# A change to a kernel

A Trainium2 kernel in Tile. Each change is traced through the code before it is run; then its result is given, and at the end why.

## The inputs

From the reference program:

~~~python
kernel_name = 'mk_seq_preln_d1_jaxref_r8_99ad74'
_drawn_inputs = setup_inputs
def setup_inputs(seed: int=0):
    np.random.seed(seed)
    _w = jnp.asarray
    def _L0_attn_setup():
        import jax, jax.numpy as jnp
        import numpy as np
        import math
        HIDDEN = 512
        NUM_HEADS = 32
        HEAD_DIM = HIDDEN // NUM_HEADS
        SCALE = 1.0 / HEAD_DIM
        def _alibi_slopes(n_heads: int) -> np.ndarray:
            cp2 = 2 ** math.floor(math.log2(n_heads))
            base = 2 ** (-2 ** (-(math.log2(cp2) - 3)))
            slopes = base ** np.arange(1, cp2 + 1, dtype=np.float32)
            if cp2 != n_heads:
                extra_base = 2 ** (-2 ** (-(math.log2(2 * cp2) - 3)))
                n_rem = min(cp2, n_heads - cp2)
                extra = extra_base ** np.arange(1, 1 + 2 * n_rem, 2, dtype=np.float32)
                slopes = np.concatenate([slopes, extra])
            return slopes.astype(np.float32)
        key = jax.random.key(seed)
        k1, k2, k3, k4, k5 = jax.random.split(key, 5)
        B, S = (2, 256)
        return {'hidden_states': jax.random.normal(k1, (B, S, HIDDEN), dtype=jnp.float32), 'w_attn': jax.random.normal(k2, (HIDDEN, 3 * HIDDEN), dtype=jnp.float32) * 0.02, 'b_attn': jnp.zeros((3 * HIDDEN,), dtype=jnp.float32), 'w_proj': jax.random.normal(k3, (HIDDEN, HIDDEN), dtype=jnp.float32) * 0.02, 'b_proj': jnp.zeros((HIDDEN,), dtype=jnp.float32)}
    _L0_attn_in = _L0_attn_setup()
    def _L0_ffn_setup():
        import jax, jax.numpy as jnp
        import numpy as np
        HIDDEN = 512
        INTER = 1376
        key = jax.random.key(seed)
        k0, k1, k2, k3 = jax.random.split(key, 4)
        scale_h = 1.0 / np.sqrt(HIDDEN)
        scale_i = 1.0 / np.sqrt(INTER)
        return {'x': jax.random.normal(k0, (4, 32, HIDDEN), dtype=jnp.float32), 'w_gate': jax.random.normal(k1, (INTER, HIDDEN), dtype=jnp.float32) * scale_h, 'w_up': jax.random.normal(k2, (INTER, HIDDEN), dtype=jnp.float32) * scale_h, 'w_down': jax.random.normal(k3, (HIDDEN, INTER), dtype=jnp.float32) * scale_i}
    _L0_ffn_in = _L0_ffn_setup()
    _d = {'L0_attn_hidden_states': _L0_attn_in['hidden_states'], 'L0_attn_w_attn': _L0_attn_in['w_attn'], 'L0_attn_b_attn': _L0_attn_in['b_attn'], 'L0_attn_w_proj': _L0_attn_in['w_proj'], 'L0_attn_b_proj': _L0_attn_in['b_proj'], 'L0_ffn_w_gate': _L0_ffn_in['w_gate'], 'L0_ffn_w_up': _L0_ffn_in['w_up'], 'L0_ffn_w_down': _L0_ffn_in['w_down']}
    _x0 = _d['L0_attn_hidden_states']
    _d['L0_attn_hidden_states'] = jax.random.normal(jax.random.fold_in(jax.random.key(seed), 1), (4, 512, 512), dtype=_x0.dtype)
    del _x0
    return _d
def setup_inputs(seed=0):
    import zlib
    import numpy as np
    out = dict(_drawn_inputs(seed))
    spreads = {'L0_attn_b_attn': (0.0, 0.1), 'L0_attn_b_proj': (0.0, 0.1)}
    factors = {}
    for name, (base, spread) in spreads.items():
        noise = np.random.default_rng([zlib.crc32(name.encode()), seed]).standard_normal(out[name].shape)
        drawn = base * np.exp(spread * noise) if base else spread * noise
        out[name] = jnp.asarray(drawn.astype(out[name].dtype))
    for name, factor in factors.items():
        out[name] = (out[name] * factor).astype(out[name].dtype)
    return out
~~~

## The kernel

This version passes the check below. Lines that stand in the diff are not repeated here, as marked.

~~~python
from contextlib import ExitStack
import numpy as np
import concourse.bass as bass
import concourse.tile as tile
from concourse import mybir
from concourse.masks import make_identity
from concourse._compat import with_exitstack
F32 = mybir.dt.float32
FR = mybir.dt.float32r
BF = mybir.dt.bfloat16
AF = mybir.ActivationFunctionType
ALU = mybir.AluOpType
PSUM = bass.MemoryType.PSUM
DRAM = bass.MemoryType.DRAM
B, S, HID, H, D = 4, 512, 512, 32, 16
INTER = 1376
NIT = 11
EPS = 1e-5
SCALE = 1.0 / D
NT = S // 128
# ... lines 21 to 85 stand in the diff
            act.copy(hi, raw)
# ... lines 87 to 275 stand in the diff
        sp.dma_start(lc, u3[:, 16, :].rearrange("h (a q) -> h a q", a=16))
        rc = ph1.tile([128, 32], F32, tag="rc", bufs=2, name="rc")
        dve.reciprocal(rc, lc)
        rd = dr.tile([8, S], F32, tag="rd", bufs=2, name="rd")
        sp.dma_start(rd.rearrange("h (a q) -> (h a) q", a=16), rc)
# ... lines 281 to 398 stand in the diff
    return hi.astype(np.float32), (a.astype(np.float64) - hi).astype(np.float32)
def _constants():
    slopes = (np.float64(2.0 ** (-(2.0 ** -2))) ** np.arange(1, H + 1, dtype=np.float32)).astype(np.float32)
    hi, lo = _parts(slopes)
    pos = np.arange(S, dtype=np.float32) - 256.0
    c = np.zeros((4, 2, 2, 12, 2, 2, S), np.float32)
    at = np.arange(S) // 64
    for h in range(H):
        r = c[h // 8, h % 8 // 4, h % 2, :, h % 4 // 2]
        r[0, 0], r[0, 1] = hi[h], pos
        r[1, 0], r[1, 1] = -pos, hi[h]
        r[2, 0], r[2, 1] = lo[h], pos
        r[3, 0], r[3, 1] = -pos, lo[h]
        for n in range(1, 8):
            r[3 + n, 0], r[3 + n, 1] = at == n - 1, FAR * (at >= n)
        r[11, 1] = 1.0
    mask = np.zeros((128, S), np.float32)
    mask[:, S - 128 :] = np.where(np.arange(128)[None] > np.arange(128)[:, None], -1e30, 0.0)
    return c.reshape(4, 2, 2, 12, 4 * S), mask
def kernel(**inputs):
    import concourse.bacc as bacc
    from concourse.bass_utils import run_bass_kernel_spmd
    a = {n.split("_", 2)[2] if n.startswith("L0_attn") else n[3:]: np.asarray(v) for n, v in inputs.items()}
    x = a["hidden_states"].reshape(B * S, HID)
    w = a["w_attn"]
    wqk = w[:, : 2 * HID].reshape(NK, 128, 2, 4, 4, 2, D).transpose(3, 1, 0, 2, 5, 6, 4).reshape(4, 128, NK, 256)
    bqk = a["b_attn"][: 2 * HID].reshape(2, 4, 4, 2, D).transpose(3, 4, 2, 0, 1).reshape(128, 8)
    wg, wu = a["ffn_w_gate"].T, a["ffn_w_up"].T
    gu = np.stack([wg, wu]).reshape(2, NK, 128, INTER)
    wgu = gu[..., : 10 * 128].reshape(2, NK, 128, 10, 128).transpose(3, 2, 0, 1, 4).reshape(10, 128, 2 * NK, 128)
    wgul = gu[..., 10 * 128 :].transpose(2, 0, 1, 3).reshape(128, 2 * NK, INTER - 1280)
    cst, mask = _constants()
    arrays = {
        "x": x, "wqk": wqk, "wv": w[:, 2 * HID :], "bqk": bqk, "bv": a["b_attn"][None, 2 * HID :], "wp": a["w_proj"],
        "bp": a["b_proj"][None], "wgu": wgu, "wgul": wgul, "wd": a["ffn_w_down"].T, "cst": cst, "mask": mask,
    }
    arrays = {f"in_{n}": np.ascontiguousarray(v) for n, v in arrays.items()}
# ... lines 436 to 442 stand in the diff
~~~

## The check

Each version is built for the chip and then run in the instruction-level simulator with its race detector on. The run must end, and the outputs must be finite and agree with the reference within bounds. A version can fail by a data race, a semaphore race, a deadlock, NaN or inf, wrong values, a read of memory that it has not written, or a refusal by the build. The simulator fills memory that was never written with NaN and refuses most reads of bytes that still belong to an earlier tile. Tile gives a tile its slot at its first write; tiles of one tag take their slots in the order in which the code first writes them, while other ready work may be reordered; a deadlock over slots is found when the kernel is built.

## Change 1, to the kernel above

~~~diff
--- before.py
+++ after.py
@@ -21,65 +21,69 @@
 NK = HID // 128
 KA, KB = 52, 60
 FAR = -30000.0
+PRM = dict(av0=7.0, av1=10.8, av2=12.8, boff=0.3, mx=11.2, ld=10.25, ffn=311.0, ffs=10.0, pj3=331.0, h15=323.6, nb=5.0,
+           t4=11, xb=9, P=8)
 def f(ap):
     return ap.bitcast(F32)
 @with_exitstack
 def block_kernel(ctx, tc, x, wqk, wv, bqk, bv, wp, bp, wgu, wgul, wd, cst, mask, out):
     nc = tc.nc
-    pe, act, dve, pool, sp = nc.tensor, nc.scalar, nc.vector, nc.gpsimd, nc.sync
+    act, dve, pool, sp = nc.scalar, nc.vector, nc.gpsimd, nc.sync
+    def matmul(*args, **kw):
+        tc.keep_in_program_order(nc.tensor.matmul(*args, **kw))
+    def transpose(*args):
+        tc.keep_in_program_order(nc.tensor.transpose(*args))
     cp = ctx.enter_context(tc.tile_pool(name="cst", bufs=1))
     wb = ctx.enter_context(tc.tile_pool(name="wb", bufs=1))
     com = ctx.enter_context(tc.tile_pool(name="com", bufs=1))
     dr = ctx.enter_context(tc.tile_pool(name="dr", bufs=1, space=DRAM))
     ps = ctx.enter_context(tc.tile_pool(name="ps", bufs=1, space=PSUM))
-    def bank(tag, bufs):
-        return ps.tile([128, 512], F32, tag=tag, bufs=bufs, name=tag)
-    def b_mm():
-        return bank("mm", 2)
-    def b_sb():
-        return bank("sb", 3)
-    def b_pa():
-        return bank("pa", 2)
-    def b_av():
-        return bank("av", 1)
+    def bank():
+        return ps.tile([128, 512], F32, tag="bank", bufs=8, name="bank")
     ident = cp.tile([128, 128], F32, name="ident")
     make_identity(nc, ident)
     nhalf = cp.tile([128, NT], F32, name="nhalf")
     pool.memset(nhalf, -0.5)
-    def layer_norm(src, b, xnT):
-        xs = []
-        mv = com.tile([128, NT, 2], F32, tag="mv", bufs=2, name="mv")
-        for t in range(NT):
-            xt = com.tile([128, HID], F32, tag="x", bufs=4, name="xt")
+    def norm_steps(src, b, xs):
+        box = {}
+        def stats(t):
+            if t == 0:
+                box["mv"] = com.tile([128, NT, 2], F32, tag="mv", bufs=2, name="mv")
+            xt = com.tile([128, HID], F32, tag="x", bufs=PRM["xb"], name="xt")
             sp.dma_start(xt, src[b * S + t * 128 : b * S + (t + 1) * 128, :])
             st = com.tile([128, 6], F32, tag="bst", bufs=2, name="st")
             dve.bn_stats(st, xt)
-            dve.bn_aggr(mv[:, t, :], st)
+            dve.bn_aggr(box["mv"][:, t, :], st)
             xs.append(xt)
-        ve = com.tile([128, NT], F32, tag="ve", bufs=2, name="ve")
-        pool.tensor_scalar(ve, mv[:, :, 1], EPS, None, ALU.add)
-        r0 = com.tile([128, NT], F32, tag="r0", bufs=2, name="r0")
-        pool.tensor_tensor(r0, ve, nhalf, ALU.pow)
-        r1 = com.tile([128, NT], F32, tag="r1", bufs=2, name="r1")
-        dve.tensor_tensor(r1, r0, r0, ALU.mult)
-        dve.tensor_tensor(r1, r1, ve, ALU.mult)
-        dve.tensor_scalar(r1, r1, -0.5, 1.5, ALU.mult, ALU.add)
-        dve.tensor_tensor(r1, r1, r0, ALU.mult)
-        for t in range(NT):
-            dve.tensor_scalar(xs[t], xs[t], mv[:, t, 0:1], r1[:, t : t + 1], ALU.subtract, ALU.mult)
-        for k in range(NK):
-            p = b_mm()
+        def scale():
+            ve = com.tile([128, NT], F32, tag="ve", bufs=2, name="ve")
+            pool.tensor_scalar(ve, box["mv"][:, :, 1], EPS, None, ALU.add)
+            r0 = com.tile([128, NT], F32, tag="r0", bufs=2, name="r0")
+            pool.tensor_tensor(r0, ve, nhalf, ALU.pow)
+            r1 = com.tile([128, NT], F32, tag="r1", bufs=2, name="r1")
+            dve.tensor_tensor(r1, r0, r0, ALU.mult)
+            dve.tensor_tensor(r1, r1, ve, ALU.mult)
+            dve.tensor_scalar(r1, r1, -0.5, 1.5, ALU.mult, ALU.add)
+            dve.tensor_tensor(r1, r1, r0, ALU.mult)
+            box["r1"] = r1
+        def apply(t):
+            mv = box["mv"]
+            dve.tensor_scalar(xs[t], xs[t], mv[:, t, 0:1], box["r1"][:, t : t + 1], ALU.subtract, ALU.mult)
+        return [(stats, t) for t in range(NT)] + [(scale,)] + [(apply, t) for t in range(NT)]
+    def transposed(xs, xnT, ks=range(NK)):
+        for k in ks:
+            p = bank()
             for t in range(NT):
-                pe.transpose(p[:, t * 128 : (t + 1) * 128], xs[t][:, k * 128 : (k + 1) * 128], ident)
+                transpose(p[:, t * 128 : (t + 1) * 128], xs[t][:, k * 128 : (k + 1) * 128], ident)
             act.copy(xnT[k][:, 0, :], p)
             dve.tensor_tensor(xnT[k][:, 1, :], p, f(xnT[k][:, 0, :]), ALU.subtract)
     def xnT_tiles(pl):
-        return [pl.tile([128, 2, S], FR, tag="xnT", bufs=4, name="xnT") for _ in range(NK)]
+        return [pl.tile([128, 2, S], FR, tag="t4", bufs=PRM["t4"], name="xnT") for _ in range(NK)]
     def mm3(p, pairs):
         n = 0
         for (wh, wl), (xh, xl) in pairs:
             for a, c in ((wh, xh), (wh, xl), (wl, xh)):
-                pe.matmul(p, a, c, start=(n == 0), stop=(n == 3 * len(pairs) - 1))
+                matmul(p, a, c, start=(n == 0), stop=(n == 3 * len(pairs) - 1))
                 n += 1
     def split(hi, lo, raw, eng="dve"):
         if eng == "act":
@@ -87,189 +91,225 @@
         else:
             dve.tensor_copy(hi, raw)
         dve.tensor_tensor(lo, raw, f(hi), ALU.subtract)
-    def raw_tile(shape, src):
-        r = com.tile([128, 1024], F32, tag="raw", bufs=1, name="raw")
-        n = int(np.prod(shape[1:]))
-        v = r[: shape[0], :n]
-        if len(shape) == 3:
-            v = v.rearrange("p (a c) -> p a c", a=shape[1])
-        elif len(shape) == 4:
-            v = v.rearrange("p (a b c) -> p a b c", a=shape[1], b=shape[2])
+    def raw_tile(src):
+        p, n = src.shape[0], int(np.prod(src.shape[1:]))
+        r = com.tile([128, 512], F32, tag="x", bufs=PRM["xb"], name="raw")
+        v = r[:p, :n]
+        if len(src.shape) == 3:
+            v = v.rearrange("p (a c) -> p a c", a=src.shape[1])
         sp.dma_start(v, src)
         return v
     def load_wqk(hg):
         w = wb.tile([128, 2, NK, 256], FR, tag=f"w{hg}", name="wqk_t")
-        r = raw_tile([128, NK, 256], wqk[hg])
-        hq, hk = w[:, 0, :, 0:128], w[:, 0, :, 128:256]
-        dve.tensor_scalar(hq, r[:, :, 0:128], SCALE, None, ALU.mult)
-        dve.scalar_tensor_tensor(w[:, 1, :, 0:128], r[:, :, 0:128], SCALE, f(hq), ALU.mult, ALU.subtract)
-        act.copy(hk, r[:, :, 128:256])
-        dve.tensor_tensor(w[:, 1, :, 128:256], r[:, :, 128:256], f(hk), ALU.subtract)
+        for n in range(2):
+            k = slice(2 * n, 2 * n + 2)
+            r = raw_tile(wqk[hg, :, k, :])
+            hq, hk = w[:, 0, k, 0:128], w[:, 0, k, 128:256]
+            dve.tensor_scalar(hq, r[:, :, 0:128], SCALE, None, ALU.mult)
+            dve.scalar_tensor_tensor(w[:, 1, k, 0:128], r[:, :, 0:128], SCALE, f(hq), ALU.mult, ALU.subtract)
+            act.copy(hk, r[:, :, 128:256])
+            dve.tensor_tensor(w[:, 1, k, 128:256], r[:, :, 128:256], f(hk), ALU.subtract)
         return w
     def load_rows(src, k2, tag):
         w = wb.tile([128, 2, 2, 512], FR, tag=tag, name="wrow_t")
-        r = raw_tile([128, 2, 512], src[k2 * 256 : k2 * 256 + 256, :].rearrange("(k p) c -> p k c", p=128))
-        split(w[:, 0], w[:, 1], r, "act")
+        for n in range(2):
+            r0 = k2 * 256 + n * 128
+            split(w[:, 0, n], w[:, 1, n], raw_tile(src[r0 : r0 + 128, :]), "act")
         return w
     W = [None] * 4
-    xnT = xnT_tiles(com)
-    layer_norm(x, 0, xnT)
+    Wv = [None, None]
+    Wp = [None, None]
+    xnTs = {0: xnT_tiles(com)}
+    xs0 = []
+    for fn, *args in norm_steps(x, 0, xs0):
+        fn(*args)
+    W[0] = load_wqk(0)
     bq_t = cp.tile([128, 8], F32, name="bq_t")
     sp.dma_start(bq_t, bqk)
     dve.tensor_scalar(bq_t[:, 0:4], bq_t[:, 0:4], SCALE, None, ALU.mult)
-    W[0] = load_wqk(0)
     cd = dr.tile([4, 2, 2, 12, 4 * S], FR, name="cd")
     for hg in range(4):
         pool.dma_start(cd[hg], cst[hg])
-    W[1] = load_wqk(1)
-    mask_t = cp.tile([128, S], F32, name="mask_t")
-    sp.dma_start(mask_t, mask)
-    bp_t = cp.tile([128, HID], F32, name="bp_t")
-    sp.dma_start(bp_t, bp[0:1, :].broadcast_to((128, HID)))
     x1d = dr.tile([B * S, HID], F32, name="x1d")
     p1 = ExitStack()
     ph1 = p1.enter_context(tc.tile_pool(name="ph1", bufs=1))
+    mask_t = cp.tile([128, S], F32, name="mask_t")
     bv_t = ph1.tile([128, HID], F32, name="bv_t")
-    sp.dma_start(bv_t, bv[0:1, :].broadcast_to((128, HID)))
-    Wv = [None, None]
-    Wp = [None, None]
-    def qk_proj(hg, xnT):
-        cs = []
-        for qk in range(2):
-            c = com.tile([128, 2, S], FR, tag="hl", bufs=3, name="c")
-            p = b_mm()
-            m = slice(qk * 128, qk * 128 + 128)
-            mm3(p, [((W[hg][:, 0, k, m], W[hg][:, 1, k, m]), (xnT[k][:, 0, :], xnT[k][:, 1, :])) for k in range(NK)])
+    bp_t = cp.tile([128, HID], F32, name="bp_t")
+    events = []
+    def at(t, fn, *args):
+        events.append((t, len(events), fn, args))
+    def spread(t0, t1, steps):
+        for n, (fn, *args) in enumerate(steps):
+            at(t0 + (n + 0.5) * (t1 - t0) / len(steps), fn, *args)
+    def mm3_steps(get_p, pairs, done):
+        todo = [(a, c) for (w, x2) in pairs for a, c in ((w(0), x2(0)), (w(0), x2(1)), (w(1), x2(0)))]
+        box = {}
+        def one(n):
+            if n == 0:
+                box["p"] = get_p()
+            a, c = todo[n]
+            matmul(box["p"], a(), c(), start=(n == 0), stop=(n == len(todo) - 1))
+            if n == len(todo) - 1:
+                done(box["p"])
+        return [(one, n) for n in range(len(todo))]
+    qds = {}
+    stacks = {}
+    vals = {}
+    aTs = {}
+    uds = {}
+    def qk_steps(u, qk):
+        b, hg = divmod(u, 4)
+        m = slice(qk * 128, qk * 128 + 128)
+        def w(k):
+            return lambda h: (lambda: W[hg][:, h, k, m])
+        def xx(k):
+            return lambda h: (lambda: xnTs[b][k][:, h, :])
+        def done(p):
+            c = com.tile([128, 2, S], FR, tag="t4", bufs=PRM["t4"], name="c")
             bias = bq_t[:, qk * 4 + hg : qk * 4 + hg + 1]
             act.activation(c[:, 0, :], p, AF.Identity, bias=bias)
             dve.scalar_tensor_tensor(c[:, 1, :], p, bias, f(c[:, 0, :]), ALU.add, ALU.subtract)
-            cs.append(c)
-        return cs
-    def stacks_of(hg, cs):
-        qd = dr.tile([3, 128, 2, S], F32, tag="qd", bufs=3, name="qd")
-        rows = qd.rearrange("n p q c -> p n q c")
-        for qk, his, lo in ((0, slice(0, 2), 2), (1, slice(0, 3, 2), 1)):
-            sp.dma_start(rows[:, his, qk, :], f(cs[qk])[:, 0:1, :].broadcast_to((128, 2, S)))
-            sp.dma_start(rows[:, lo, qk, :], f(cs[qk])[:, 1, :])
-        src = qd.rearrange("n (a d s l) q c -> n a s d (l q c)", a=2, d=D, s=2)
-        sts = []
-        for s in range(2):
-            st = ph1.tile([128, 2, 2, S], FR, tag="st", bufs=4, name="st")
-            sf = f(st).rearrange("p l q c -> p (l q c)")
-            for a in range(2):
-                for n in range(3):
-                    sp.dma_start(sf[64 * a + 16 * n : 64 * a + 16 * n + 16, :], src[n, a, s])
-                sp.dma_start(sf[64 * a + 48 : 64 * a + 60, :], f(cd[hg, s, a]))
-            sts.append(st)
-        return sts
-    def v_proj(xnT):
-        vs = []
-        for t in range(NT):
+            if qk == 0:
+                qds[u] = dr.tile([3, 128, 2, S], F32, tag="qd", bufs=3, name="qd")
+            rows = qds[u].rearrange("n p q c -> p n q c")
+            his, lo = ((slice(0, 2), 2), (slice(0, 3, 2), 1))[qk]
+            sp.dma_start(rows[:, his, qk, :], f(c)[:, 0:1, :].broadcast_to((128, 2, S)))
+            sp.dma_start(rows[:, lo, qk, :], f(c)[:, 1, :])
+        return mm3_steps(bank, [(w(k), xx(k)) for k in range(NK)], done)
+    def v_steps(b, t):
+        c = slice(t * 128, t * 128 + 128)
+        def w(k):
+            return lambda h: (lambda: xnTs[b][k][:, h, c])
+        def xx(k):
+            return lambda h: (lambda: Wv[k // 2][:, h, k % 2, :])
+        def done(p):
             v = ph1.tile([128, 33, 17], F32, tag="v", bufs=6, name="v")
             pool.memset(v[:, :, 16:17], 1.0)
             pool.memset(v[:, 32, 0:16], 0.0)
-            p = b_mm()
-            c = slice(t * 128, t * 128 + 128)
-            mm3(p, [((xnT[k][:, 0, c], xnT[k][:, 1, c]), (Wv[k // 2][:, 0, k % 2, :], Wv[k // 2][:, 1, k % 2, :])) for k in range(NK)])
             dve.tensor_tensor(
                 v[:, 0:32, 0:16],
                 p.rearrange("p (h d) -> p h d", d=16),
                 bv_t.rearrange("p (h d) -> p h d", d=16),
                 ALU.add,
             )
-            vs.append(v.rearrange("p h d -> p (h d)"))
-        return vs
-    def pass_a(st):
-        M = ph1.tile([128, 16], F32, tag="M", bufs=2, name="M")
-        junk = ph1.tile([128, S], BF, tag="junk", bufs=1, name="junk")
+            vals[b, t] = v.rearrange("p h d -> p (h d)")
+        return mm3_steps(bank, [(w(k), xx(k)) for k in range(NK)], done)
+    def proj_steps(b, t):
+        c = slice(t * 128, t * 128 + 128)
+        def w(k):
+            return lambda h: (lambda: aTs[4 * b + k][:, h, c])
+        def xx(k):
+            return lambda h: (lambda: Wp[k // 2][:, h, k % 2, :])
+        def done(p):
+            r0 = b * S + t * 128
+            xr = com.tile([128, HID], F32, tag="x", bufs=PRM["xb"], name="xr")
+            sp.dma_start(xr, x[r0 : r0 + 128, :])
+            pool.tensor_tensor(xr, xr, bp_t, ALU.add)
+            dve.tensor_tensor(xr, p, xr, ALU.add)
+            sp.dma_start(x1d[r0 : r0 + 128, :], xr)
+        return mm3_steps(bank, [(w(k), xx(k)) for k in range(4)], done)
+    def load_stack(su):
+        u, s = divmod(su, 2)
+        src = qds[u].rearrange("n (a d s l) q c -> n a s d (l q c)", a=2, d=D, s=2)
+        st = ph1.tile([128, 2, 2, S], FR, tag="st", bufs=4, name="st")
+        sf = f(st).rearrange("p l q c -> p (l q c)")
+        for a in range(2):
+            for n in range(3):
+                sp.dma_start(sf[64 * a + 16 * n : 64 * a + 16 * n + 16, :], src[n, a, s])
+            sp.dma_start(sf[64 * a + 48 : 64 * a + 60, :], f(cd[u % 4, s, a]))
+        stacks[su] = st
+    def pass_a(su, t0):
+        box = {}
         def scores(p, c0, c, i):
             l, r0 = c // 2, 64 * (c % 2)
-            n = 128 * (i + 1)
-            pe.matmul(
+            st, n = stacks[su], 128 * (i + 1)
+            matmul(
                 p[:, c0 : c0 + n], st[r0 : r0 + KA, l, 0, 128 * i : 128 * i + 128], st[r0 : r0 + KA, l, 1, 0:n],
                 start=True, stop=True,
             )
         def top(p, c0, c, i):
             n = 128 * (i + 1)
             dve.tensor_tensor_reduce(
-                junk[:, :n], p[:, c0 : c0 + n], mask_t[:, S - n :], 1.0, -3.0e38, ALU.add, ALU.max,
-                M[:, 4 * c + i : 4 * c + i + 1],
+                box["junk"][:, :n], p[:, c0 : c0 + n], mask_t[:, S - n :], 1.0, -3.0e38, ALU.add, ALU.max,
+                box["M"][:, 4 * c + i : 4 * c + i + 1],
             )
+        def fill(parts):
+            if not box:
+                box["M"] = ph1.tile([128, 16], F32, tag="M", bufs=2, name="M")
+                box["junk"] = ph1.tile([128, S], BF, tag="junk", bufs=1, name="junk")
+            p = bank()
+            for part in parts:
+                scores(p, *part)
+            for part in parts:
+                top(p, *part)
+        fills = []
         for c in range(4):
-            p = b_pa()
-            scores(p, 0, c, 3)
-            top(p, 0, c, 3)
-            p = b_pa()
-            scores(p, 0, c, 2)
-            scores(p, 384, c, 0)
-            top(p, 0, c, 2)
-            top(p, 384, c, 0)
-        for a in range(2):
-            p = b_pa()
-            for c in (a, a + 2):
-                scores(p, 128 * (c - a), c, 1)
-            for c in (a, a + 2):
-                top(p, 128 * (c - a), c, 1)
-        p = b_pa()
-        pe.transpose(p[0:16, 0:128], M, ident)
-        mt = ph1.tile([16, 128], FR, tag="mt", bufs=2, name="mt")
-        act.activation(mt, p[0:16, 0:128], AF.Copy, scale=-1.0)
-        for l in range(2):
-            sp.dma_start(
-                f(st)[KB - 1 : 128 : 64, l, 0, :].rearrange("a (i q) -> a i q", i=4),
-                f(mt)[8 * l : 8 * l + 8, :],
-            )
-    def pass_b(st, vs, hg, s, ud):
+            fills += [[(0, c, 3)], [(0, c, 2), (384, c, 0)]]
+        fills += [[(0, a, 1), (256, a + 2, 1)] for a in range(2)]
+        for n, parts in enumerate(fills):
+            at(t0 + n, fill, parts)
+        def maxima():
+            p = bank()
+            transpose(p[0:16, 0:128], box["M"], ident)
+            mt = ph1.tile([16, 128], FR, tag="mt", bufs=2, name="mt")
+            act.activation(mt, p[0:16, 0:128], AF.Copy, scale=-1.0)
+            for l in range(2):
+                sp.dma_start(
+                    f(stacks[su])[KB - 1 : 128 : 64, l, 0, :].rearrange("a (i q) -> a i q", i=4),
+                    f(mt)[8 * l : 8 * l + 8, :],
+                )
+        at(t0 + PRM["mx"], maxima)
+    def pass_b(su, t0):
+        u, s = divmod(su, 2)
+        b, hg = divmod(u, 4)
+        box = {}
+        P = {}
         def scores(p, c0, c, j):
             l, r0 = c // 2, 64 * (c % 2)
-            n = S - 128 * j
-            pe.matmul(
+            st, n = stacks[su], S - 128 * j
+            matmul(
                 p[:, c0 : c0 + n], st[r0 : r0 + KB, l, 1, 128 * j : 128 * j + 128], st[r0 : r0 + KB, l, 0, 128 * j : S],
                 start=True, stop=True,
             )
-        def expd(p, step, blocks):
-            P = ph1.tile([128, S], F32, tag="P", bufs=8, name="P")
-            act.activation(P, p, AF.Exp)
-            d = P.rearrange("p (a q) -> p a q", q=128)[:, 0 : 1 + step * (blocks - 1) : step, :]
+        def fill(parts, step):
+            p = bank()
+            for part in parts:
+                scores(p, *part)
+            pt = ph1.tile([128, S], F32, tag="P", bufs=PRM["P"], name="P")
+            act.activation(pt, p, AF.Exp)
+            d = pt.rearrange("p (a q) -> p a q", q=128)[:, 0 : 1 + step : max(step, 1), :]
             pool.affine_select(
-                d, d, pattern=[[0, blocks], [1, 128]], compare_op=ALU.is_ge, fill=0.0, base=0, channel_multiplier=-1
+                d, d, pattern=[[0, len(parts)], [1, 128]], compare_op=ALU.is_ge, fill=0.0, base=0, channel_multiplier=-1
             )
-            return P
-        U = b_av()
-        def av(Ps, c0s, j):
-            n = S - 128 * j
+            for c0, c, j in parts:
+                P[c, j] = pt[:, c0 : c0 + S - 128 * j]
+        def av(j):
+            if j == 0:
+                box["U"] = bank()
             for c in range(4):
                 h = hg * 8 + s * 4 + c
-                pe.matmul(
-                    U[32 * c : 32 * c + 32, 128 * j : S], vs[j][:, 17 * h : 17 * h + 32], Ps[c][:, c0s[c] : c0s[c] + n],
+                matmul(
+                    box["U"][32 * c : 32 * c + 32, 128 * j : S], vals[b, j][:, 17 * h : 17 * h + 32], P[c, j],
                     start=(j == 0), stop=(j == 2),
                 )
-        X = []
-        for c in range(4):
-            p = b_sb()
-            scores(p, 0, c, 0)
-            X.append(expd(p, 1, 1))
-        av(X, (0,) * 4, 0)
-        Y = []
-        for c in range(4):
-            p = b_sb()
-            scores(p, 0, c, 1)
-            scores(p, 384, c, 3)
-            Y.append(expd(p, 3, 2))
-        av(Y, (0,) * 4, 1)
-        av(Y, (384,) * 4, 3)
-        Z = []
-        for a in range(2):
-            p = b_sb()
-            scores(p, 0, a, 2)
-            scores(p, 256, a + 2, 2)
-            Z.append(expd(p, 2, 2))
-        av(Z + Z, (0, 0, 256, 256), 2)
-        ue = ph1.tile([128, S], F32, tag="ue", bufs=2, name="ue")
-        act.copy(ue, U)
-        sp.dma_start(ud[128 * s : 128 * s + 128, :], ue)
-    def attn_heads(ud):
-        u3 = ud.rearrange("(h r) q -> h r q", r=32)
+            if j == 2:
+                ue = ph1.tile([128, S], F32, tag="ue", bufs=2, name="ue")
+                act.copy(ue, box["U"])
+                if s == 0:
+                    uds[u] = dr.tile([256, S], F32, tag="ud", bufs=4, name="ud")
+                sp.dma_start(uds[u][128 * s : 128 * s + 128, :], ue)
+        fills = [([(0, c, 0)], 0) for c in range(4)]
+        fills += [([(0, c, 1), (384, c, 3)], 3) for c in range(4)]
+        fills += [([(0, a, 2), (256, a + 2, 2)], 2) for a in range(2)]
+        for n, args in enumerate(fills):
+            at(t0 + n, fill, *args)
+        at(t0 + PRM["av0"], av, 0)
+        at(t0 + PRM["av1"], av, 1)
+        at(t0 + PRM["av1"], av, 3)
+        at(t0 + PRM["av2"], av, 2)
+    def attn_heads(u):
+        u3 = uds[u].rearrange("(h r) q -> h r q", r=32)
         uc = ph1.tile([128, S], F32, tag="uc", bufs=2, name="uc")
         sp.dma_start(uc, u3[:, 0:16, :])
         lc = ph1.tile([128, 32], F32, tag="lc", bufs=2, name="lc")
@@ -281,118 +321,168 @@
         rb = ph1.tile([128, S], F32, tag="rb", bufs=1, name="rb")
         sp.dma_start(rb, rd.rearrange("h (o q) -> h o q", o=1).broadcast_to((8, 16, S)))
         pool.tensor_tensor(uc, uc, rb, ALU.mult)
-        aT = ph1.tile([128, 2, S], FR, tag="aT", bufs=4, name="aT")
+        aT = com.tile([128, 2, S], FR, tag="t4", bufs=PRM["t4"], name="aT")
         act.copy(aT[:, 0, :], uc)
         dve.tensor_tensor(aT[:, 1, :], uc, f(aT[:, 0, :]), ALU.subtract)
-        return aT
-    def out_proj(b, aTs):
-        for t in range(NT):
-            r0 = b * S + t * 128
-            xr = com.tile([128, HID], F32, tag="o", bufs=3, name="xr")
-            sp.dma_start(xr, x[r0 : r0 + 128, :])
-            pool.tensor_tensor(xr, xr, bp_t, ALU.add)
-            p = b_mm()
-            c = slice(t * 128, t * 128 + 128)
-            mm3(p, [((aTs[k][:, 0, c], aTs[k][:, 1, c]), (Wp[k // 2][:, 0, k % 2, :], Wp[k // 2][:, 1, k % 2, :])) for k in range(4)])
-            dve.tensor_tensor(xr, p, xr, ALU.add)
-            sp.dma_start(x1d[r0 : r0 + 128, :], xr)
-    units = [(b, hg) for b in range(B) for hg in range(4)]
-    stacks, vals, aTs = {}, {}, {}
-    xnTs = {0: xnT}
-    def prep(u):
-        b, hg = units[u]
-        stacks[u] = stacks_of(hg, qk_proj(hg, xnTs[b]))
-    prep(0)
-    W[2], W[3] = load_wqk(2), load_wqk(3)
-    for s in range(2):
-        pass_a(stacks[0][s])
-    for n in range(2):
-        Wv[n] = load_rows(wv, n, f"w{4 + n}")
-    vals[0] = v_proj(xnTs[0])
-    prep(1)
-    for n in range(2):
-        Wp[n] = load_rows(wp, n, f"w{6 + n}")
-    for u, (b, hg) in enumerate(units):
-        ud = dr.tile([256, S], F32, tag="ud", bufs=2, name="ud")
-        for s in range(2):
-            pass_b(stacks[u][s], vals[b], hg, s, ud)
-            if u + 1 < len(units):
-                pass_a(stacks[u + 1][s])
-            if s == 0 and u >= 1:
-                aTs[u - 1] = attn_heads(uds)
-            if s == 0 and hg == 1 and b >= 1:
-                out_proj(b - 1, [aTs[4 * (b - 1) + k] for k in range(4)])
-        uds = ud
-        if u + 2 < len(units):
-            if hg == 2:
-                xnTs[b + 1] = xnT_tiles(com)
-                layer_norm(x, b + 1, xnTs[b + 1])
-            prep(u + 2)
-            if hg == 3:
-                vals[b + 1] = v_proj(xnTs[b + 1])
-    aTs[15] = attn_heads(uds)
-    out_proj(3, [aTs[12 + k] for k in range(4)])
-    p1.close()
-    ph2 = ctx.enter_context(tc.tile_pool(name="ph2", bufs=1))
-    GU, DN = [], []
+        aTs[u] = aT
+    NS = 2 * 4 * B
+    def gemms(t0, t1, *items):
+        spread(10.0 * t0, 10.0 * t1, [s for item in items for s in item])
+    def weights_1():
+        W[1] = load_wqk(1)
+        sp.dma_start(bv_t, bv[0:1, :].broadcast_to((128, HID)))
+        sp.dma_start(mask_t, mask)
+        for n in range(2):
+            Wv[n] = load_rows(wv, n, f"w{4 + n}")
+        W[2] = load_wqk(2)
+    def weights_2():
+        W[3] = load_wqk(3)
+        sp.dma_start(bp_t, bp[0:1, :].broadcast_to((128, HID)))
+        for n in range(2):
+            Wp[n] = load_rows(wp, n, f"w{6 + n}")
+    def xT_first():
+        transposed(xs0, xnTs[0])
+    def xT_next(b, t0):
+        xs = []
+        spread(t0 - 12.0, t0 - 2.0, norm_steps(x, b, xs))
+        def tp(k):
+            if k == 0:
+                xnTs[b] = xnT_tiles(com)
+            transposed(xs, xnTs[b], [k])
+        spread(t0, t0 + PRM["nb"], [(tp, k) for k in range(NK)])
+    at(-60.0, xT_first)
+    at(-50.0, weights_1)
+    gemms(-5, -4, qk_steps(0, 0), qk_steps(0, 1))
+    at(-40.0, load_stack, 0)
+    at(-40.0, load_stack, 1)
+    gemms(-4, -3, qk_steps(1, 0), qk_steps(1, 1))
+    at(-30.0, load_stack, 2)
+    at(-30.0, load_stack, 3)
+    gemms(-3, -2, v_steps(0, 0), v_steps(0, 1))
+    pass_a(0, -30.0)
+    gemms(-2, -1, v_steps(0, 2), v_steps(0, 3))
+    pass_a(1, -20.0)
+    gemms(-1, 0, qk_steps(2, 0), qk_steps(2, 1))
+    at(0.0, weights_2)
+    for su in range(NS):
+        t0 = 10.0 * su
+        pass_b(su, t0 + PRM["boff"])
+        if su + 2 < NS:
+            pass_a(su + 2, t0)
+        if su + 4 < NS:
+            at(t0 + PRM["ld"], load_stack, su + 4)
+    for b in range(B):
+        t = 8 * b
+        if b:
+            gemms(t, t + 0.8, v_steps(b, 2), v_steps(b, 3))
+        gemms(t + 0.8, t + 2, qk_steps(4 * b + 3, 0), qk_steps(4 * b + 3, 1))
+        if b + 1 < B:
+            xT_next(b + 1, 10.0 * t + 20.0)
+            u = 4 * b + 4
+            gemms(
+                t + 2.5, t + 8, qk_steps(u, 0), qk_steps(u, 1), qk_steps(u + 1, 0), qk_steps(u + 1, 1),
+                qk_steps(u + 2, 0), qk_steps(u + 2, 1), v_steps(b + 1, 0), v_steps(b + 1, 1),
+            )
+    for b in range(B - 1):
+        p0 = 8 * B - 6 + 2 * b
+        gemms(p0, p0 + 2, *[proj_steps(b, t) for t in range(NT)])
+        for k in range(4):
+            at(10.0 * p0 - 15.0 + 2.0 * k, attn_heads, 4 * b + k)
+    for k in range(3):
+        at(10.0 * NS - 8.0 + 2.0 * k, attn_heads, 12 + k)
+    at(PRM["h15"], attn_heads, 15)
+    gemms(PRM["pj3"] / 10, PRM["pj3"] / 10 + 4, *[proj_steps(3, t) for t in range(NT)])
+    GU, DN = {}, {}
+    late = {}
     def wslot(n):
+        n = n if n < 6 else (n + 2 if n < 15 else n - 9)
         if n < 8:
             return wb.tile([128, 2, 1024], FR, tag=f"w{n}", name="wf")
-        return ph2.tile([128, 2, 1024], FR, tag=f"f{n}", name="wf")
-    slot = 0
-    for it in range(NIT):
+        return late["pool"].tile([128, 2, 1024], FR, tag=f"f{n}", name="wf")
+    def load_gu(it, slot):
         m = min(128, INTER - it * 128)
         w = wslot(slot)
-        slot += 1
         n = 2 * NK * m
-        r = raw_tile([128, 2 * NK, m], wgu[it] if m == 128 else wgul)
-        rf = r.rearrange("p a c -> p (a c)")
-        split(w[:, 0, :n], w[:, 1, :n], rf, "act")
-        GU.append(w[:, :, :n].rearrange("p h (g k m) -> p h g k m", g=2, k=NK))
+        src = wgu[it] if m == 128 else wgul
+        for g in range(2):
+            r = raw_tile(src[:, g * NK : g * NK + NK, :]).rearrange("p a c -> p (a c)")
+            c = slice(g * NK * m, (g + 1) * NK * m)
+            split(w[:, 0, c], w[:, 1, c], r, "act")
+        GU[it] = w[:, :, :n].rearrange("p h (g k m) -> p h g k m", g=2, k=NK)
+    def load_dn(it, slot):
+        w = wslot(slot).rearrange("p h (i c) -> p h i c", i=2)
+        for i in range(2):
+            if it + i < NIT:
+                m = min(128, INTER - (it + i) * 128)
+                r = raw_tile(wd[(it + i) * 128 : (it + i) * 128 + m, :])
+                split(w[:m, 0, i, :], w[:m, 1, i, :], r, "act")
+                DN[it + i] = w[:, :, i, :]
+    def open_late():
+        p1.close()
+        late["pool"] = ctx.enter_context(tc.tile_pool(name="ph2", bufs=1))
+    loads = []
+    for it in range(NIT):
+        loads.append((load_gu, it, len(loads)))
         if it % 2 == 0:
-            wdn = wslot(slot).rearrange("p h (i c) -> p h i c", i=2)
-            slot += 1
-        r = raw_tile([m, HID], wd[it * 128 : it * 128 + m, :])
-        split(wdn[:m, 0, it % 2, :], wdn[:m, 1, it % 2, :], r, "act")
-        DN.append(wdn[:, :, it % 2, :])
-    for b in range(B):
-        xT = xnT_tiles(com if b % 2 == 0 else ph2)
-        layer_norm(x1d, b, xT)
-        accs = None
-        def down(it, hl, accs):
+            loads.append((load_dn, it, len(loads)))
+    spread(262.0, 320.0, loads[:6])
+    t_late = PRM["h15"] + 0.1
+    at(t_late, open_late)
+    spread(t_late + 0.1, t_late + 0.2, loads[6:15])
+    at(PRM["pj3"] + 40.1, loads[15][0], *loads[15][1:])
+    at(PRM["pj3"] + 40.1, loads[16][0], *loads[16][1:])
+    def ffn(b, times):
+        box = {}
+        xs = []
+        t0 = times[0]
+        spread(t0 - 40.0, t0 - 10.0, norm_steps(x1d, b, xs))
+        def tp(k):
+            if k == 0:
+                box["xT"] = xnT_tiles(com)
+            transposed(xs, box["xT"], [k])
+        spread(t0 - 10.0, t0, [(tp, k) for k in range(NK)])
+        def up_gate(it):
             m = min(128, INTER - it * 128)
+            xT = box["xT"]
+            p = []
+            for g in range(2):
+                p.append(bank())
+                mm3(p[g][:m], [((GU[it][:, 0, g, k], GU[it][:, 1, g, k]), (xT[k][:, 0, :], xT[k][:, 1, :])) for k in range(NK)])
+            sg = com.tile([128, S], F32, tag="x", bufs=PRM["xb"], name="sg")
+            act.activation(sg[:m], p[0][:m], AF.Silu)
+            dve.tensor_tensor(sg[:m], sg[:m], p[1][:m], ALU.mult)
+            hl = com.tile([128, 2, S], FR, tag="t4", bufs=PRM["t4"], name="hl")
+            act.copy(hl[:m, 0, :], sg[:m])
+            dve.tensor_tensor(hl[:m, 1, :], sg[:m], f(hl[:m, 0, :]), ALU.subtract)
+            box[it] = hl
+        def down(it):
+            m = min(128, INTER - it * 128)
+            if it == 0:
+                box["accs"] = [bank() for _ in range(NT)]
             for t in range(NT):
                 c = slice(t * 128, t * 128 + 128)
                 for n, (a, w) in enumerate(((0, 0), (1, 0), (0, 1))):
-                    pe.matmul(
-                        accs[t], hl[:m, a, c], DN[it][:m, w, :],
+                    matmul(
+                        box["accs"][t], box[it][:m, a, c], DN[it][:m, w, :],
                         start=(it == 0 and n == 0), stop=(it == NIT - 1 and n == 2),
                     )
-        prev = None
+        def finish():
+            for t in range(NT):
+                r0 = b * S + t * 128
+                xr = com.tile([128, HID], F32, tag="x", bufs=PRM["xb"], name="xr")
+                sp.dma_start(xr, x1d[r0 : r0 + 128, :])
+                dve.tensor_tensor(xr, box["accs"][t], xr, ALU.add)
+                sp.dma_start(out[r0 : r0 + 128, :], xr)
         for it in range(NIT):
-            m = min(128, INTER - it * 128)
-            pg = b_mm()
-            mm3(pg[:m], [((GU[it][:, 0, 0, k], GU[it][:, 1, 0, k]), (xT[k][:, 0, :], xT[k][:, 1, :])) for k in range(NK)])
-            pu = b_pa()
-            mm3(pu[:m], [((GU[it][:, 0, 1, k], GU[it][:, 1, 1, k]), (xT[k][:, 0, :], xT[k][:, 1, :])) for k in range(NK)])
-            sg = ph2.tile([128, S], F32, tag="sg", bufs=2, name="sg")
-            act.activation(sg[:m], pg[:m], AF.Silu)
-            dve.tensor_tensor(sg[:m], sg[:m], pu[:m], ALU.mult)
-            hl = com.tile([128, 2, S], FR, tag="hl", bufs=3, name="hl")
-            act.copy(hl[:m, 0, :], sg[:m])
-            dve.tensor_tensor(hl[:m, 1, :], sg[:m], f(hl[:m, 0, :]), ALU.subtract)
-            if prev is not None:
-                if accs is None:
-                    accs = [b_sb(), b_sb(), b_sb(), b_av()]
-                down(it - 1, prev, accs)
-            prev = hl
-        down(NIT - 1, prev, accs)
-        for t in range(NT):
-            r0 = b * S + t * 128
-            xr = com.tile([128, HID], F32, tag="o", bufs=3, name="xr")
-            sp.dma_start(xr, x1d[r0 : r0 + 128, :])
-            dve.tensor_tensor(xr, accs[t], xr, ALU.add)
-            sp.dma_start(out[r0 : r0 + 128, :], xr)
+            at(times[it], up_gate, it)
+            at(times[it] + 15.0, down, it)
+        at(times[-1] + 15.1, finish)
+    for b in range(B):
+        ffn(b, [PRM["ffn"] + PRM["ffs"] * (b * NIT + it) for it in range(NIT)])
+    for _, _, fn, args in sorted(events, key=lambda e: e[:2]):
+        fn(*args)
+    if "pool" not in late:
+        p1.close()
 def _parts(a):
     m, e = np.frexp(a.astype(np.float64))
     hi = np.ldexp(np.rint(m * 4096.0), e - 12)
@@ -436,7 +526,7 @@
     nc = bacc.Bacc("TRN2", target_bir_lowering=False, num_devices=1)
     args = [nc.dram_tensor(n, v.shape, F32, kind="ExternalInput").ap() for n, v in arrays.items()]
     args.append(nc.dram_tensor("out_x", (B * S, HID), F32, kind="ExternalOutput").ap())
-    with tile.TileContext(nc) as tc:
+    with tile.TileContext(nc, schedule_with_timeline_sim=True) as tc:
         block_kernel(tc, *args)
     r = run_bass_kernel_spmd(nc, [arrays], core_ids=[0])
     return np.asarray(r.results[0]["out_x"]).reshape(B, S, HID)
~~~

### Trace

1. The hunks, in order.
- H1: adds `PRM`; matmuls and transposes are held in program order; four PSUM tags become one, `bank`, bufs=8; `layer_norm` splits into steps; `x` goes from 4 to 9 bufs; `xnT` moves to tag `t4`, bufs=11.
- H2: `raw_tile` moves to tag `x`, 512 wide; weight loads run in halves; an event list `at`/`spread` orders the code; `c` moves to `t4`; `ud` gets 4 bufs; passes A and B become timed fills.
- H3: `aT`, `hl` move to `t4`; `sg`, `xr` to `x`; projections of batches 0–2 move to t=260–320; `wslot` is remapped; `ph2` opens late.
- H4: `schedule_with_timeline_sim=True`.

2. Does every name exist before use? `qk_steps(1,·)` at -40..-30 needs `W[1]`, set at -50. `pass_a(0,-30.0)` fill 0 is registered after `load_stack` 0. `load_stack(su+4)` runs at 10su+10.25: su=0 needs `qds[2]` (written -10..0); su=2 needs `qds[3]` (8..20); su=4, at 50.25, needs `qds[4]`. That span is 25..80 with 96 steps, 6.875 per item, so `qds[4]` is complete at 38.75, `qds[5]` at 52.5 (needed 70.25), `qds[6]` at 66.25. `vals[1,0]` lands at 73.1, needed at 87.3; `vals[1,3]` at 88, needed at 91.1. All producers precede their readers.

3. `ud`, tag `ud`, bufs=4, in the DRAM pool. It is created in `av(2)` when `s == 0`, at 10su+0.3+12.8 = 20u+13.1. The first write is `sp.dma_start(uds[u][128 * s : ...], ue)`. The only reader is `attn_heads(u)`: `sp.dma_start(uc, u3[:, 0:16, :])` and the `lc` load.

4. When does `attn_heads` run? `p0 = 8 * B - 6 + 2 * b` gives 26, 28, 30. `10.0 * p0 - 15.0 + 2.0 * k` gives:
- u=0..3 at 245, 247, 249, 251;
- u=4..7 at 265..271;
- u=8..11 at 285..291;
- u=12..14 at 312, 314, 316, and u=15 at 323.6.

5. Live `ud` tiles. Creation times: u0 13.1, u1 33.1, u2 53.1, u3 73.1, u4 93.1, up to u11 at 233.1. No tile is read before 245, so twelve are live at that point against four slots. The fifth tile, `uds[4]`, written at 93.1, needs a slot that only `attn_heads(0..3)` frees. The passing code had bufs=2 with `attn_heads(uds)` one unit behind, so two tiles sufficed; the count of 4 does not fit the new distance of up to 232 time units.

6. Can reordering pull `attn_heads(0)` forward and free the slot? Its reads of `uds[0]` go into `uc` (tag `uc`, bufs=2) and `lc` (bufs=2). These tags are first written at 245, so `uc` and `lc` for u0 and u1 have free slots as soon as the data lands. `lc` feeds `rc`, `rd`, `rb`, tags used only in `attn_heads`, and then `pool.tensor_tensor(uc, uc, rb, ALU.mult)`. So `uds[0]` and `uds[1]` can be released early. Step 5's count is therefore relieved by two: six `ud` tiles can be written.

7. What frees `uc`? Its last readers are `act.copy(aT[:, 0, :], uc)` and the subtract into `aT[:, 1, :]`. `aT` is in tag `t4`. Tiles of one tag are first written in code order, so `aT` of u0 (code time 245) comes after every earlier `t4` tile. Those include `c` of `qk_steps` for u=12..14 (span 185..240) and `xnTs[3]` (180..185). `uc` for u2 therefore cannot be loaded until those exist, and `uds[2..5]` hold all four slots.

8. The seventh tile. `uds[6]` is written at 133.1 (su=12) and has no slot. Its DMA reads `ue` (bufs=2), so the `ue` of su=12 stays held. For su=13 the DMA targets the same `uds[6]` and also blocks, holding the second `ue`. At su=14, `av(2)` at 153.1, `act.copy(ue, box["U"])` has no slot, so that `U` bank is never released.

9. Does that stop the TensorE stream? Each later su takes a `U` bank in `av(0)` at 10su+7.3, and its copy waits on `ue` in tag order. Held banks: su14 (147.3), su15, su16, su17, su18 (187.3), su19, su20, su21 (217.3). That is all eight banks of `bank` by 217.3. After that any `bank()` first write blocks, beginning with the fills at about 218. Matmuls are kept in program order, so everything behind them blocks.

10. Are the needed `t4` tiles reached before that? For b=2 the span is 185..240, items ending at 191.9, 198.75, 205.6, 212.5, 219.4, 226.25. The `c` tiles of `qk_steps(14,0)` and `qk_steps(14,1)` are written at about 219 and 226. `qk_steps(14,1)` asks for its bank near 219.7, after 217.3, so it gets none. Its `c` precedes `aT` of u0 in tag `t4`. The cycle closes: `aT0` waits on `c(14,1)`, which waits on a bank, which waits on `ue`, which waits on a `ud` slot, which waits on `uc`, which waits on `aT0`. No order of ready work breaks it, provided the lines left out of `attn_heads` add no other reader path; the printed `uc` load alone is a required reader of each `ud`.

11. `bank` elsewhere. `U` is held from t0+7.3 to t0+13.1, a projection bank for about 7 units, and fills are short-lived, so 8 suffices without the stall. In the FFN, 4 `accs` plus 2 per `up_gate` plus one transpose is 7.

12. PSUM flags. `av(0)` writes all 512 columns with `start=True`, each `c` in its own quadrant; the Trainium skill, "PSUM — Partial Sum Buffer", states that such a matmul clears bits only on the quadrants it writes, so the four groups are independent. In `fill`, a second `start=True` in a bank clears bits and leaves data, and nothing accumulates there.

13. `affine_select` view: step 0 gives `0:1:1`, one block; step 3 gives `0:4:3`, two; step 2 gives `0:3:2`, two. Each equals `len(parts)`.

14. SBUF per partition. `wb` 8×8 = 64 KiB; `x` 9×2 = 18; `t4` 11×4 = 44; `cst` about 4.7; `ph1`: `st` 32, `P` 16, `v` 6×2244 B ≈ 13.2, `bv_t` 2, `junk` 1, `ue` 4, `uc` 4, `rb` 2, `mt` 1, small tiles under 1, about 76. The total is near 207 against about 208 usable. In bytes: 65536 + 18432 + 45056 + 4700 (`cst`) + about 300 (small `com`) + 32768 + 16384 + 13500 + 2048 + 1024 + 4096 + 4096 + 2048 + 1024 + 640 ≈ 211650, below about 212,800 by about 1.1 KiB. It fits unless padding is larger. `ph2` holds `f8`..`f16`, 72 KiB, after `ph1` closes, which is smaller.

15. `wslot`: slots 0–5 reuse `w0`–`w5`, slots 15 and 16 map to `w6`, `w7`, written at 371.1, after the last `Wp` matmul near 370.6. `down(10)` for b=0 is at 426, later still.

16. Weighing. The slot cycle of steps 7–10 over `ud`, `uc`, `t4`, `ue` and `bank` holds on every schedule and should be found when the kernel is built. The SBUF margin is thin, so a refusal for space is the second candidate. The forecast is a deadlock.

Verdict before the run: it deadlocks (chance of passing: 7 in 100).

### Result

The version passed the check.

## Why change 1 passed

A near version deadlocked:

~~~text
DeadlockException: Deadlock detected!
Tile wf_6274 (needed by I-6277, InstTensorCopy from kernel.py::90) is waiting for a slot of tag 'w6' of pool 'wb' (bufs=1); all of that tag's slots are held by wrow_t_545.
Tile wf_6283 (needed by I-6286, InstTensorCopy from kernel.py::90) is waiting for a slot of tag 'w7' of pool 'wb' (bufs=1); all of that tag's slots are held by wrow_t_554.
If the tiles on a line above must be live at the same time, raise bufs= for their tag or give some of them another tag.
  line 526, in kernel: with tile.TileContext(nc, schedule_with_timeline_sim=True) as tc:
~~~

From that version to this one:

~~~diff
--- before.py
+++ after.py
@@ -22,5 +22,5 @@
 KA, KB = 52, 60
 FAR = -30000.0
-PRM = dict(av0=7.0, av1=10.8, av2=12.8, boff=0.3, mx=11.2, ld=10.25, ffn=311.0, ffs=10.0, pj3=331.0, h15=323.0, nb=5.0,
+PRM = dict(av0=7.0, av1=10.8, av2=12.8, boff=0.3, mx=11.2, ld=10.25, ffn=311.0, ffs=10.0, pj3=331.0, h15=323.6, nb=5.0,
            t4=11, xb=9, P=8)
 def f(ap):
@@ -396,4 +396,5 @@
     late = {}
     def wslot(n):
+        n = n if n < 6 else (n + 2 if n < 15 else n - 9)
         if n < 8:
             return wb.tile([128, 2, 1024], FR, tag=f"w{n}", name="wf")
@@ -428,5 +429,7 @@
     t_late = PRM["h15"] + 0.1
     at(t_late, open_late)
-    spread(t_late + 0.1, t_late + 0.2, loads[6:])
+    spread(t_late + 0.1, t_late + 0.2, loads[6:15])
+    at(PRM["pj3"] + 40.1, loads[15][0], *loads[15][1:])
+    at(PRM["pj3"] + 40.1, loads[16][0], *loads[16][1:])
     def ffn(b, times):
         box = {}
~~~

The near version failed at the reuse of `w6` and `w7`. They hold `Wp` (`wrow_t`) until the batch-3 projection, spread over 331..371, whose last reads fall at 365.6 (`w6`) and 370.6 (`w7`).

In the near version, slots 6 and 7 went straight to those tags, as `GU[4]` and `DN[4]`. `up_gate(4)` at 351 and `down(4)` at 366 come before those last reads, and `tc.keep_in_program_order` holds matmuls in code order. So the matmul waits for `wf`, `wf` waits for the slot, and the slot waits for a later matmul. The message names the middle link: `wf_6274` waiting for 'w6' held by `wrow_t_545`, and `wf_6283` for 'w7'. The matmul link is likely, not named.

The rule comes from the message and the code: a bufs=1 tag takes a new tile only after the holder's last reader.

`n = n if n < 6 else (n + 2 if n < 15 else n - 9)` sends slots 6–14 to `f8`–`f16` and slots 15, 16 to `w6`, `w7`. These load at 371.1 and are first read at 411 and 426. The kernel before the change loaded all FFN weights after the last `out_proj`.

The `h15` line mends a separate fault that the message does not name. At 323.0 `attn_heads(15)` would read `uds[15]` before `av(2)` of su=31, at 323.1, writes its second half; 323.6 comes after that write.

The `ud` cycle did not occur; the DRAM tag likely does not block at `bufs=4`. The chip: not run.

The trace in hindsight. Step 5 went wrong: "twelve are live at that point against four slots". It assumed that a tag in `dr`, opened with `space=DRAM`, blocks at `bufs` as an SBUF tag does. Steps 6–10 and 16 rest on it. Given that assumption the cycle closes, so the pass points at the assumption. How the builder places DRAM tiles is not printed.

The code showed the gap: `ud` was the only DRAM link in the cycle, and the earlier kernel never held more `ud` tiles than `bufs=2`, so nothing had tested the limit. "Holds on every schedule" was unearned.

Step 10 speaks of "lines left out of `attn_heads`"; the function is printed whole across listing and diff. Step 15 closed the real risk but missed the first reader, `up_gate(10)` at 411. The space refusal of step 16 did not occur.

To carry over. When a forecast slot cycle runs through a DRAM-pool tag, treat its `bufs` limit as unproven and weigh the verdict accordingly. When a bufs=1 weight tag is reused under program-ordered matmuls, check that the new tile's first reader comes after the old tile's last reader.
